# A change to a kernel

A Trainium2 kernel in raw Bass. Each change is traced through the code before it is run; then its result is given, and at the end why.

## The inputs

From the reference program:

~~~python
kernel_name = 'mk_decoder_preln_d1_seqx_r4_4c4cb6'
~~~

The reference program's inputs, by name, type and shape:

~~~text
x: float32 [4, 512, 512]
ctx_2048: float32 [4, 64, 512]
itok_Sx4_0_63: int32 [512, 4]
L0_attn_Wq: float32 [512, 1536]
L0_attn_Wk: float32 [512, 1536]
L0_attn_Wv: float32 [512, 3072]
L0_attn_conv_q: float32 [1536, 4]
L0_attn_conv_k: float32 [1536, 4]
L0_attn_conv_v: float32 [3072, 4]
L0_attn_Wb: float32 [512, 16]
L0_attn_Wa: float32 [512, 16]
L0_attn_A_log: float32 [16]
L0_attn_dt_bias: float32 [16]
L0_attn_Wg: float32 [512, 3072]
L0_attn_norm_weight: float32 [192]
L0_attn_Wo: float32 [3072, 512]
L0_xattn_desc_router: float32 [64, 512]
L0_xattn_W_q: float32 [512, 512]
L0_xattn_b_q: float32 [512]
L0_ffn_gate_w: float32 [2048, 512]
L0_ffn_gate_b: float32 [2048]
L0_ffn_val_w: float32 [2048, 512]
L0_ffn_val_b: float32 [2048]
L0_ffn_out_w: float32 [512, 2048]
L0_ffn_out_b: float32 [512]
~~~

## The kernel

This version passes the check below. Parts that the changes do not touch are left out, as marked.

~~~python
from contextlib import ExitStack
import numpy as np
import concourse.bass as bass
from concourse import mybir
P = 128
F32 = mybir.dt.float32
F16 = mybir.dt.float16
BF16 = mybir.dt.bfloat16
I32 = mybir.dt.int32
U32 = mybir.dt.uint32
ALU = mybir.AluOpType
ACT = mybir.ActivationFunctionType
AXX = mybir.AxisListType.X
ds = bass.ds
B, T, D = 4, 512, 512
H, DK, DV = 16, 96, 192
KC = D // P
NT = B * T // P
CH = T // P
HB = P // 2
LV = 6
QKV = 2 * DK + DV
NS = H * CH
FF = 4 * D
# ... lines 25 to 28 left out
LN_EPS, EPS = 1e-5, 1e-6
# ... lines 30 to 32 left out
N_W, N_C = 3, 16
N_J = N_W * N_C
TERN = N_J // 2 + 1
G_, BETA, EG, NEG = range(4)
# ... lines 37 to 39 left out
C_U, C_GT, C_ID = 0, P, 2 * P
# ... lines 41 to 44 left out
C_ALL = C_MK + 3
C_B = 16
# ... lines 47 to 50 left out
I_STRIDE = C_B * HB + C_B
# ... lines 52 to 67 left out
def over(ap, axis, n):
    a = ap.unsqueeze(axis)
    shape = list(a.shape)
    shape[axis] = n
    return a.broadcast_to(shape)
# ... lines 73 to 76 left out
def stage_norm_and_scalars(nc, io, keep):
    x_sb, hhi, hlo, sc, dec, cst, bank, M, cb = (keep[k] for k in ("x", "hhi", "hlo", "sc", "dec", "cst", "bank", "M", "cb"))
    with ExitStack() as ctx:
        def sb(name, shape, dt=F32):
            return ctx.enter_context(nc.sbuf_tensor("n_" + name, shape, dt))
        def sem(name):
            return ctx.enter_context(nc.semaphore("n_" + name))
# ... lines 84 to 119 left out
        stat = sem("stat")
# ... lines 121 to 296 left out
        self.p, self.pm = u % 2, (u + 1) % 2
# ... lines 298 to 300 left out
        self.project, self.turn, self.recur, self.output = project, turn, recur, output
# ... lines 302 to 310 left out
def stage_delta_rule(nc, io, keep):
    x_sb, hhi, hlo, sc, dec, cst, bank, gam, tern_in, tern_out, smv = (keep[k] for k in ("x", "hhi", "hlo", "sc", "dec", "cst", "bank", "gam", "tern", "tern_out", "smv"))
    with ExitStack() as ctx:
        def sb(name, shape, dt=F32):
            return ctx.enter_context(nc.sbuf_tensor("d_" + name, shape, dt))
        def sem(name):
            return ctx.enter_context(nc.semaphore("d_" + name))
        st = sb("st", [P, KC * DV + 2 * D])
# ... lines 319 to 329 left out
        yv = [sb(f"yv{q}", [P, 2, B, P]) for q in range(2)]
# ... lines 331 to 334 left out
        nsse = sb("nsse", [P, B])
        nrec = sb("nrec", [P, B])
        Dn = sb("Dn", [P, B])
# ... lines 338 to 357 left out
        X = sb("X", [P, B, HB])
        XT = sb("XT", [P, B, P])
        S = sb("S", [DK, B, DV])
        Q = sb("Q", [P, B, DV])
        Dl = sb("Dl", [P, B, DV])
        K2 = sb("K2", [P, B, DK])
        thg = sb("thg", [P, 2 * DV])
        gate = sb("gate", [P, B, DV])
# ... lines 366 to 372 stand in the diff
        ohl = sb("ohl", [P, B, 3, P], F16)
        onT = sb("onT", [P, 3, B, P], F16)
        idh = sb("idh", [P, P], F16)
        fw = sb("fw", [P, D])
        ft = sb("ft", [P, D], BF16)
        fsum = sb("fsum", [P, N_W, N_C])
        fall = sb("fall", [P, N_W])
        rgam = sb("rgam", [P, N_W])
        nround = sb("nround", [P, 1])
        ring = nc.dram_tensor("lt_blocks", (N_BLOCK * R_STRIDE,), F32).ap()
        img = [nc.dram_tensor(f"x_blocks{q}", (N_BLOCK * I_STRIDE,), F32).ap() for q in range(2)]
# ... lines 384 to 395 stand in the diff
        U = cst[:, C_U:C_U + P]
        held = keep["held"]
        def hold(eng, sem, value):
            eng.wait_ge(sem, value)
            if not isinstance(value, int):
                eng.sem_inc(held[str(eng.engine)], 1)
        def past(eng, name, value):
            if not isinstance(value, int):
                if eng.engine == nc.vector.engine:
                    eng.wait_ge(s[name], value)
                else:
                    hold(eng, s[name], value)
            elif value > 0:
                eng.wait_ge(s[name], value)
        @block.sync
        def _(sp):
            def load_a(h):
# ... lines 413 to 415 left out
                for name, at, w, lo, n in (("Wq", Q_AT, DK, 0, DK), ("Wv", V_AT, DV, 0, VM), ("Wk", K_AT, DK, 0, DK),
                                           ("Wv", VE_AT, DV, VM, DV - VM)):
                    src = io["L0_attn_" + name].rearrange("(k p) n -> p k n", p=P)
                    sp.dma_start(st_a[:, :, at:at + n], src[:, :, ds(h * w + lo, n)]).then_inc(s["st_a_in"], 16)
            nwt = io["L0_attn_norm_weight"].rearrange("(p one) -> p one", one=1)
            sp.dma_start(nw[:, 0:1], nwt[0:P]).then_inc(s["par_in"], 16)
            for h in range(2):
                sp.dma_start(nw[h * HB:(h + 1) * HB, 1:2], nwt[P:DV]).then_inc(s["par_in"], 16)
            cq, ck, cv = (io["L0_attn_conv_" + n].rearrange("(h c) k -> c h k", h=H) for n in "qkv")
            v0, v1 = P - DK, 2 * P - DK
            sp.dma_start(cw[0:DK, :, 0, :], cq).then_inc(s["par_in"], 16)
            sp.dma_start(cw[DK:P, :, 0, :], cv[0:v0]).then_inc(s["par_in"], 16)
            sp.dma_start(cw[:, :, 1, :], cv[v0:v1]).then_inc(s["par_in"], 16)
            sp.dma_start(cw[0:DK, :, 2, :], ck).then_inc(s["par_in"], 16)
            sp.dma_start(cw[DK:P, :, 2, :], cv[v1:DV]).then_inc(s["par_in"], 16)
            load_a(0)
            load_a(1)
            def load_go(k):
                hold(sp, s["wa_ready"], min(k + 2, H) if isinstance(k, int) else k + 2)
                sp.dma_start(st_g, io["L0_attn_Wg"].rearrange("(k p) n -> p k n", p=P)[:, :, ds(k * DV, DV)]).then_inc(s["st_g_in"], 16)
# ... lines 436 to 438 left out
            rows = ring.rearrange("(b x) -> b x", b=B)[:, 0:P * P].rearrange("b (p e) -> p b e", p=P)
# ... lines 440 to 462 left out
            def scatter(st):
# ... lines 464 to 471 left out
                for h in range(2):
                    hf, at = slice(h * HB, (h + 1) * HB), h * (HB // C_B) * I_STRIDE
# ... lines 474 to 492 left out
            sp.dma_start(XTb[:, :], io["cst"][0:N_BLOCK, C_IB:C_HOST]).then_inc(s["block_in"], 16)
# ... lines 494 to 496 left out
        def _(pool):
            def prepare():
# ... lines 499 to 502 left out
                nc.gpsimd.tensor_tensor(Y16[:, :, :, :, :].rearrange("p b u w e -> p b (u w e)"), over(ident[:, 0:HB], 1, B),
                                        over(ident[:, HB:P], 1, B), ALU.add).then_inc(s["const_ready"], 1)
                nc.gpsimd.tensor_copy(idh[:, :], ident).then_inc(s["const_ready"], 1)
                hold(pool, s["par_in"], 16 * 8)
                nc.gpsimd.tensor_scalar(cw[:, :, :, :], cw[:, :, :, :], 0.5 / SHW, None, ALU.mult).then_inc(s["const_ready"], 1)
                nc.gpsimd.tensor_scalar(nw[:, :], nw[:, :], SW, None, ALU.mult).then_inc(s["const_ready"], 1)
                nc.gpsimd.memset(nround[:, :], -ROUND).then_inc(s["const_ready"], 1)
            def exponents(n):
                past(pool, "dif_done", n)
# ... lines 512 to 518 stand in the diff
                past(pool, "E_ready", m + 1)
                hold(pool, s["kappa_done"], 4 * m + 2)
                past(pool, "PT_ready", m - 1)
                nc.gpsimd.tensor_tensor(Em[q][:, :, :], E[:, :, :], UB[:, :, :], ALU.mult).then_inc(s["Em_ready"], 1)
                past(pool, "V_ready", m)
                nc.gpsimd.tensor_tensor(kinv[:, :], sse[:, :], phalf[:, :], ALU.pow).then_inc(s["kappa_done"], 1)
            def values(m, q):
                hold(pool, s["kappa_done"], 4 * m + 3)
                past(pool, "tok_read", B * m + B)
                past(pool, "d_done", 2 * m - 2)
                for at, lo, hi in ((V_AT, 0, VM), (VE_AT, VM, DV)):
                    last = nc.gpsimd.tensor_tensor(V[q][:, :, lo:hi], tok[q][:, :, at:at + hi - lo], over(kinv[:, :], 2, hi - lo), ALU.mult)
                last.then_inc(s["V_ready"], 1)
            def step(st):
                n, m, c = st.n, st.n + 1, st.c
                if st.output:
                    past(pool, "ssq_done", B * n)
                    nc.gpsimd.tensor_scalar(ms[:, :], sso[:, :], NORM / DV, None, ALU.mult).then_inc(s["r_ready"], 1)
                    past(pool, "r_ready", 3 * n - 2)
                    nc.gpsimd.tensor_tensor(ms[:, :], ms[:, :], epsq[st.pm][:, :], ALU.add).then_inc(s["r_ready"], 1)
# ... lines 539 to 550 left out
                if st.turn:
# ... lines 552 to 557 left out
                    nc.gpsimd.tensor_scalar(epsq[st.pm][:, :], ss[:, :], EPS, EPS * DK * NORM, ALU.add, ALU.mult).then_inc(s["kappa_done"], 1)
# ... lines 559 to 563 left out
        def _(pe):
# ... lines 565 to 579 left out
                if part == parts - 1:
                    last.then_inc(s["proj_done"], 1)
            def to_tokens(st, i):
# ... lines 583 to 590 stand in the diff
                last.then_inc(s["tok_done"], 1)
            def exponent_sums(st):
                m = st.n + 1
                past(pe, "Gm_ready", m + 1)
                past(pe, "E_ready", m)
                past(pe, "O_ready", 2 * st.n)
                nc.tensor.matmul(bank[5][:, :], cst[:, C_GT:C_GT + P], Gm[:, :, :].rearrange("p b t -> p (b t)"),
# ... lines 598 to 612 stand in the diff
                    last = nc.tensor.matmul(bank[6][:, i * P:(i + 1) * P], key[:, i, :], key[:, i, :], start=True, stop=True)
                last.then_inc(s["key_done"], 1)
            def queries(st):
                n, key = st.n, yv[st.p][0:DK, 1, :, :]
                past(pe, "S_ready", B * n + B)
                past(pe, "silu_done", 3 * n + 2)
                for i in range(B):
                    last = nc.tensor.matmul(bank[7][:, i * P:(i + 1) * P], key[:, i, :], qT[st.c][0:DK, i, :], start=True, stop=True)
                last.then_inc(s["qk_done"], 1)
            half = (slice(0, HB), slice(HB, P))
            lev = bank[3]
# ... lines 624 to 627 left out
            def y_16(st):
                hold(pe, s["X_loaded"], 64 * st.n + 64)
# ... lines 630 to 680 left out
            def pair_of(st, done, pair, at, lhsT, rhs, rows=P, product=True):
                if not product:
                    pe.sem_inc(s[done], 1)
                    return
                for i in range(2):
                    e = 2 * pair + i
                    last = nc.tensor.matmul(bank[at][0:rows, i * DV:(i + 1) * DV], lhsT(e), rhs(e), start=True, stop=True)
                last.then_inc(s[done], 1)
            def turn_output(st, part):
                n = st.n
                past(pe, "low_ready", n)
                if part == 0 and st.turn:
                    past(pe, "LT_ready", B * n + 2 * B)
                if part == 1 and st.recur:
                    past(pe, "W_ready", B * n + 4)
                for e, g in enumerate(((0, 1), (2,))[part]):
# ... lines 697 to 700 left out
            def output(st, i):
                n = st.n
                if i == 0:
                    past(pe, "onT_ready", 2 * n)
                    past(pe, "wo_ready", st.k + 1 if st.c else st.k)
                if i < 2 and st.recur:
                    past(pe, "qs_read", B * n + 2 * i + 2)
                if i < 2 and st.c == 0:
                    past(pe, "gate_ready", 2 * n - 1 + i)
                wh, wl = wo[st.wn]
                terms = [(onT[:, 0, i, :], wh[:, 0, :]), (onT[:, 0, i, :], wl[:, 0, :]), (onT[:, 2, i, :], wh[:, 0, :]),
                         (onT[:, 1, i, :], wh[:, 1, :]), (onT[0:HB, 1, i, :], wl[0:HB, 1, :])]
                for e, (o, w) in enumerate(terms):
                    last = nc.tensor.matmul(bank[(4, 7, 6, 5)[i]][:, :], o, w, start=(e == 0), stop=(e == len(terms) - 1))
                last.then_inc(s["wo_done"], 1)
            def step(st):
                n, c = st.n, st.c
                key, qry = yv[st.p][0:DK, 1, :, :], qT[c]
                def proj(j, part=0, parts=1):
                    if st.project:
                        projection(st, j, part, parts)
# ... lines 722 to 731 stand in the diff
                    proj(1)
                    turn(2)
                    turn(3)
                    proj(2)
# ... lines 736 to 746 left out
                pair_of(st, "ks_done", 1, 5, lambda i: key[:, i, :], lambda i: S[:, i, :], product=c > 0)
                turn(0)
                y_32(st)
                proj(1, 0, 3)
                x_32(st)
                turn(1)
                proj(1, 1, 3)
                proj(1, 2, 3)
                y_join(st)
                past(pe, "W_ready", B * n + 2)
                pair_of(st, "qs_done", 0, 4, lambda i: qry[0:DK, i, :], lambda i: S[:, i, :], product=c > 0)
# ... lines 758 to 763 stand in the diff
                    turn_output(st, 0)
                    turn_output(st, 1)
                proj(2)
# ... lines 767 to 773 left out
                if st.turn:
                    past(pe, "LT_ready", B * n + 2 * B)
                pair_of(st, "d_done", 0, 6, lambda i: XT[:, i, :], lambda i: V[st.p][:, i, :])
                gates(st, 1, (0,))
                past(pe, "x_added", B * n)
                pair_of(st, "d_done", 1, 5, lambda i: XT[:, i, :], lambda i: V[st.p][:, i, :])
                gates(st, 1, (1,))
                past(pe, "D_ready", 2 * n + 1)
                pair_of(st, "pd_done", 0, 6, lambda i: PT[:, i, :], lambda i: Dl[:, i, :])
                past(pe, "D_ready", 2 * n + 2)
                pair_of(st, "pd_done", 1, 5, lambda i: PT[:, i, :], lambda i: Dl[:, i, :])
                if c < CH - 1:
# ... lines 786 to 794 stand in the diff
            def tap0(st, j):
                q, t = 3 * (st.n + 2) + j, ORDER[j]
                past(a, "silu_done", q - 1)
                past(a, "proj_done", q + 1)
                nc.scalar.activation(y[(st.p + j) % 2][:, :, :].rearrange("p b t -> p (b t)"), bank[(st.p + j) % 2][:, :], ACT.Copy,
                                     scale=cw[:, ds(st.kp, 1), t, 3]).then_inc(s["tap0_done"], 1)
            def tanh(st, j):
                q = 3 * (st.n + 2) + j
                past(a, "conv_done", 7 * q + 7)
                past(a, "silu_done", q)
# ... lines 805 to 812 left out
                nc.scalar.activation(wg[0][:, :, :], st_g[:, :, :], ACT.Copy, scale=SW).then_inc(s["wg_high"], 1)
            def high_o(k, q):
                a.wait_ge(s["st_o_in"], k * 48 + 48)
# ... lines 816 to 827 stand in the diff
                    nc.scalar.activation(fw[:, :], fw[:, :], ACT.Abs, accum_out=fsum[:, i // N_C, i % N_C:i % N_C + 1]).then_inc(s["fw_done"], 1)
                    return
                j = i - N_J
                a.wait_ge(s["gam_ready"], 1)
                nc.scalar.activation(fw[:, :], fw[:, :], ACT.Copy, scale=rgam[:, j // N_C:j // N_C + 1], bias=ROUND).then_inc(s["fw_done"], 1)
                a.wait_ge(s["fw_done"], N_J + 2 * j + 1)
                if j:
                    a.wait_ge(tern_out, 16 * j)
                nc.scalar.activation(ft[:, :], fw[:, :], ACT.Sign, bias=nround[:, 0:1]).then_inc(s["fw_done"], 1)
            def tokens(st, i):
                m = st.n + 1
                past(a, "tok_done", B * m + i + 1)
                if i == 0:
                    past(a, "V_ready", m - 1)
                    past(a, "K2_ready", B * st.n)
                nc.scalar.activation(tok[st.pm][:, i, :], bank[2][:, 0:QKV], ACT.Copy).then_inc(s["tok_read"], 1)
            def step(st):
                n = st.n
                def decay():
# ... lines 847 to 849 left out
                    nc.scalar.activation(E[:, :, :].rearrange("p b t -> p (b t)"), bank[5][:, :], ACT.Exp).then_inc(s["E_ready"], 1)
                lev, halves = bank[3], (slice(0, HB), slice(HB, P))
                def copy_x32():
# ... lines 853 to 855 left out
                    for h, hf in enumerate(halves):
                        for u in range(2):
                            at = h * HB + u * 32 + C_B
# ... lines 859 to 861 left out
                def copy_y32():
                    past(a, "yps_done", 3 * n + 2)
                    nc.scalar.activation(Y32[:, :, 0:32], lev[:, 3 * P:4 * P].rearrange("p (b e) -> p b e", b=B), ACT.Copy,
                                         scale=cst[:, C_MK + 2:C_MK + 3]).then_inc(s["Y_ready"], 1)
# ... lines 866 to 884 left out
                def read_qs(pair):
# ... lines 886 to 890 left out
                    for i in (2 * pair, 2 * pair + 1):
                        nc.scalar.activation(Q[:, i, :], bank[(4, 7)[pair]][:, (i % 2) * DV:(i % 2 + 1) * DV], ACT.Copy,
                                             scale=sc[:, EG, ds(n, 1), i]).then_inc(s["qs_read"], 1)
                def gate_tanh(pair):
                    past(a, "gate_done", 2 * n + pair + 1)
                    past(a, "gate_ready", 2 * n + pair)
                    nc.scalar.activation(thg[:, :], bank[(4, 7)[pair]][:, 0:2 * DV], ACT.Tanh, scale=0.5 / SHW).then_inc(s["gtanh_done"], 1)
                def read_d(pair):
                    past(a, "d_done", 2 * n + pair + 1)
                    past(a, "su_done", 2 * n)
                    nc.scalar.activation(Dl[:, 2 * pair:2 * pair + 2, :].rearrange("p b v -> p (b v)"), bank[6 - pair][:, 0:2 * DV],
                                         ACT.Copy).then_inc(s["D_ready"], 1)
# ... lines 903 to 909 stand in the diff
                        nc.scalar.activation(junk[:, i, :], O[:, i, :], ACT.Square, accum_out=sso[:, i:i + 1]).then_inc(s["ssq_done"], 1)
                def high():
                    past(a, "on_ready", B * n)
                    past(a, "onT_done", 2 * n - 2)
                    nc.scalar.activation(ohl[:, :, :, :].rearrange("p b g t -> p b (g t)")[:, :, 0:DV], on[:, :, :],
# ... lines 915 to 921 left out
                def jobs(place):
                    for i in done_jobs(st, place):
                        ternary(i)
                def heads(place):
                    if place == 0 and st.c == 0 and st.recur:
                        high_g(st.k)
                    if place == 0 and st.c == CH - 2 and st.k + 2 < H:
                        high_a(st.k + 2, st.ws)
# ... lines 930 to 936 stand in the diff
                                 (P_, lambda: tap0(st, 2)), (P_, lambda: tanh(st, 1)), (True, lambda: heads(1)), (T_, lambda: jobs(1)), (R_, lambda: gate_tanh(0)),
                                 (R_, lambda: read_d(0)), (R_, lambda: read_d(1)), (T_, turn_block), (P_, lambda: tanh(st, 2)),
                                 (R_, lambda: gate_tanh(1)), (R_, squares)):
                    if go:
                        what()
# ... lines 942 to 945 left out
        def _(v):
# ... lines 947 to 960 left out
            def conv(st, j, tap):
                q, t = 3 * (st.n + 2) + j, ORDER[j]
                if tap == 1:
                    v.wait_ge(s["tap0_done"], q + 1)
                else:
                    v.wait_ge(s["conv_done"], 7 * q + tap - 1)
                yy, pp = y[(st.p + j) % 2], bank[(st.p + j) % 2][:, :].rearrange("p (b t) -> p b t", b=B)
                nc.vector.scalar_tensor_tensor(out=yy[:, :, tap:], in0=pp[:, :, 0:P - tap], scalar=cw[:, ds(st.kp, 1), t, 3 - tap],
                                               in1=yy[:, :, tap:], op0=ALU.mult, op1=ALU.add).then_inc(s["conv_done"], 1)
                if tap < 3:
                    return
                if st.cp:
                    old = tail[st.pm][:, t, :, :]
                    for back in (1, 2, 3):
                        v.wait_ge(s["conv_done"], 7 * q + 2 + back)
                        nc.vector.scalar_tensor_tensor(out=yy[:, :, 0:back], in0=old[:, :, 3 - back:], scalar=cw[:, ds(st.kp, 1), t, 3 - back],
                                                       in1=yy[:, :, 0:back], op0=ALU.mult, op1=ALU.add).then_inc(s["conv_done"], 1)
                nc.vector.tensor_copy(tail[st.p][:, t, :, :], pp[:, :, P - 3:]).then_inc(s["conv_done"], 1 if st.cp else 4)
            def silu(st, j):
                q, t = 3 * (st.n + 2) + j, ORDER[j]
                v.wait_ge(s["tanh_done"], q + 1)
                v.wait_ge(s["conv_done"], 7 * q + 7)
                if t == 0:
                    past(v, "qs_done", 2 * st.n - 2)
                    dst = qT[st.cp][:, :, :]
                else:
# ... lines 987 to 993 stand in the diff
            def step(st):
                n, m, c = st.n, st.n + 1, st.c
                def y16():
                    v.wait_ge(s["yps_done"], 3 * n + 1)
                    for u in range(2):
                        here = slice(u * C_B, (u + 1) * C_B)
                        last = nc.vector.scalar_tensor_tensor(out=Y16[:, :, u, 0, :], in0=bank[3][:, 0:P].rearrange("p (b e) -> p b e", b=B)[:, :, here],
                                                              scalar=cst[:, C_MK + u:C_MK + u + 1],
# ... lines 1002 to 1024 stand in the diff
                def recursion(i):
                    past(v, "rec_done", 13 * m + i)
                    mul, add = ALU.mult, ALU.add
# ... lines 1028 to 1031 left out
                    elif i < 5:
                        corner, a, b = square(XTb, 2, 0, 2), square(XTb, 2, 0, 0)[:, :, 0, 1:2], square(XTb, 2, 2, 2)[:, :, 0, :]
                        M = square(Lb, 2, 0, 2)
# ... lines 1035 to 1057 left out
                def w_pair(pair):
                    v.wait_ge(s["ks_done"], 2 * n + pair + 1)
                    v.wait_ge(s["V_ready"], n + 1)
                    if c == 0:
                        v.sem_inc(s["W_ready"], 2)
                        return
                    for i in (2 * pair, 2 * pair + 1):
                        nc.vector.scalar_tensor_tensor(out=V[st.p][:, i, :], in0=bank[4 + pair][:, (i % 2) * DV:(i % 2 + 1) * DV],
                                                       scalar=sc[:, NEG, ds(n, 1), i], in1=V[st.p][:, i, :],
                                                       op0=ALU.mult, op1=ALU.add).then_inc(s["W_ready"], 1)
                def gate_pair(pair):
                    v.wait_ge(s["gtanh_done"], 2 * n + pair + 1)
                    nc.vector.scalar_tensor_tensor(out=gate[:, 2 * pair:2 * pair + 2, :].rearrange("p b v -> p (b v)"), in0=thg[:, :],
                                                   scalar=1.0, in1=bank[(4, 7)[pair]][:, 0:2 * DV], op0=ALU.add, op1=ALU.mult).then_inc(s["gate_ready"], 1)
                def out_pair(pair):
                    v.wait_ge(s["pd_done"], 2 * n + pair + 1)
                    v.wait_ge(s["qs_read"], B * n + 2 * pair + 2)
                    past(v, "ssq_done", B * n)
                    two = slice(2 * pair, 2 * pair + 2)
                    if c == 0:
                        nc.vector.tensor_copy(O[:, two, :].rearrange("p b v -> p (b v)"), bank[6 - pair][:, 0:2 * DV]).then_inc(s["O_ready"], 1)
                        return
# ... lines 1080 to 1088 stand in the diff
                                                       in1=E[:, i, :], op0=ALU.mult, op1=ALU.mult).then_inc(s["LT_ready"], 1)
                def products():
                    v.wait_ge(s["Em_ready"], n + 1)
                    v.wait_ge(s["qk_done"], n + 1)
                    past(v, "pd_done", 2 * n)
                    nc.vector.tensor_tensor(PT[:, :, :].rearrange("p b t -> p (b t)"), bank[7][:, :],
                                            Em[st.p][:, :, :].rearrange("p b t -> p (b t)"), ALU.mult).then_inc(s["PT_ready"], 1)
                def state():
                    for i in range(B):
                        if i % 2 == 0:
# ... lines 1099 to 1105 stand in the diff
                def norms():
                    v.wait_ge(s["sq_done"], m + 1)
                    past(v, "kappa_done", 4 * m)
                    nc.vector.tensor_reduce(ss[:, :], sq[:, :, :], AXX, ALU.add).then_inc(s["ss_done"], 1)
                def gated():
                    v.wait_ge(s["r_ready"], 3 * n)
                    v.wait_ge(s["O_ready"], 2 * n)
                    v.wait_ge(s["gate_ready"], 2 * n)
# ... lines 1114 to 1117 left out
                def low():
# ... lines 1119 to 1122 left out
                    nc.vector.tensor_tensor(flat[:, :, DV:2 * P], on[:, :, P:DV], flat[:, :, P:DV], ALU.subtract).then_inc(s["low_ready"], 1)
                def add_x(i):
                    v.wait_ge(s["wo_done"], B * (n - 1) + i + 1)
                    xs = x_sb[:, i * CH + (c - 1) % CH, :]
                    nc.vector.scalar_tensor_tensor(out=xs, in0=bank[(4, 7, 6, 5)[i]][:, :], scalar=1.0 / (SO * SW), in1=xs,
                                                   op0=ALU.mult, op1=ALU.add).then_inc(s["x_added"], 1)
                def token_stats():
                    if n == NS - 2:
                        v.wait_ge(s["fw_done"], 3 * N_J)
                    for at in {NS - 2: (0, 1), NS - 1: (2,), NS: (3,)}[n]:
                        for i in range(B):
                            v.wait_ge(s["x_added"], B * (NS - 4 + at) + i + 1)
                            past(v, "aggr", B * at)
                            nc.vector.bn_stats(fw[:, i * 6:i * 6 + 6], x_sb[:, i * CH + at, :]).then_inc(s["stat"], 1)
                        for i in range(B):
                            v.wait_ge(s["stat"], B * at + i + 1)
                            nc.vector.bn_aggr(smv[:, i * CH + at, :], fw[:, i * 6:i * 6 + 6]).then_inc(s["aggr"], 1)
                P_, T_, R_, O_ = st.project, st.turn, st.recur, st.output
                def rec(i):
                    return T_, lambda: recursion(i)
                if n == TERN - 1:
                    v.wait_ge(s["fw_done"], N_J)
                    nc.vector.tensor_reduce(fall[:, :], fsum[:, :, :], AXX, ALU.add).then_inc(s["fsum_ready"], 1)
                def lows(place):
                    if place == 0 and c == 0 and st.recur:
                        low_g(st.k)
                    if place == 1 and c == 0 and st.recur:
# ... lines 1150 to 1164 stand in the diff
            v.wait_ge(s["const_ready"], 8)
            low_a(0, 0)
            v.wait_ge(s["block_in"], 48)
            all_steps(step)
def stage_sets(nc, io, keep):
    x_sb, cst, bank, ffn_mv, M, cb, smv, gam = (keep[k] for k in ("x", "cst", "bank", "ffn_mv", "M", "cb", "smv", "gam"))
    with ExitStack() as ctx:
        def sb(name, shape, dt=F32):
            return ctx.enter_context(nc.sbuf_tensor("s_" + name, shape, dt))
        def sem(name):
            return ctx.enter_context(nc.semaphore("s_" + name))
# ... lines 1176 to 1198 left out
        rows = nc.dram_tensor("gate_rows", (3, FF), BF16).ap()
# ... lines 1200 to 1203 left out
        ident = cst[:, C_ID:C_ID + P]
# ... lines 1205 to 1237 left out
        def _(pe):
            def turn(c):
# ... lines 1240 to 1305 left out
        def _(v):
# ... lines 1307 to 1330 left out
            def finish(c):
                v.wait_ge(s["w0_ready"], c + 1)
                def add(i):
# ... lines 1334 to 1337 left out
                def stat(i):
# ... lines 1339 to 1373 left out
def stage_ffn(nc, io, keep):
    x_sb, cst, bank, mv, gam = (keep[k] for k in ("x", "cst", "bank", "ffn_mv", "gam"))
    wgT, wvT, woT, grow, vb, ob = (keep[k] for k in ("wgT", "wvT", "woT", "grow", "vb", "ob"))
    NH, FB, HF = FF // P, FF // 512, FF // 2
    with ExitStack() as ctx:
        def sb(name, shape, dt=F32):
            return ctx.enter_context(nc.sbuf_tensor("f_" + name, shape, dt))
        def sem(name):
            return ctx.enter_context(nc.semaphore("f_" + name))
# ... lines 1383 to 1408 left out
        def past(eng, sem, value):
            if value > 0:
                eng.wait_ge(sem, value)
# ... lines 1412 to 1419 left out
        def _(pool):
# ... lines 1421 to 1425 left out
            def split(t):
                scale = g4[t % 2][:, 2:3]
                pool.wait_ge(s["hn_ready"], t + 1)
                past(pool, s["hT_done"], t)
                nc.gpsimd.tensor_copy(s6[:, 0:3], scale.broadcast_to([P, 3])).then_inc(s["split_link"], 1)
                pool.wait_ge(s["split_link"], 4 * t + 1)
                nc.gpsimd.tensor_tensor(s2[:, :], scale.broadcast_to([P, 2]), s6[:, 0:2], ALU.subtract).then_inc(s["split_link"], 1)
                pool.wait_ge(s["split_link"], 4 * t + 2)
                nc.gpsimd.tensor_copy(s6[:, 3:5], s2[:, :]).then_inc(s["split_link"], 1)
                pool.wait_ge(s["split_link"], 4 * t + 3)
                nc.gpsimd.tensor_tensor(s6[:, 5:6], s2[:, 0:1], s6[:, 3:4], ALU.subtract).then_inc(s["split_link"], 1)
            def product(t, f):
# ... lines 1438 to 1453 left out
        def _(a):
# ... lines 1455 to 1464 left out
            def silu(t, f):
                fsl = slice(f * 512, (f + 1) * 512)
                if f == 0:
                    a.wait_ge(s["fs_ready"], 2 * t + 2)
                    past(a, s["aq_ready"], 2 * (t - 1))
                a.wait_ge(s["gate_done"], t * FB + f + 1)
                nc.scalar.activation(zg[t % 2][:, fsl], bank[f % 2][:, :], ACT.Silu, scale=fs[t % 3][:, 0:1]).then_inc(s["silu_ready"], 1)
# ... lines 1472 to 1643 left out
def build(nc, io):
    with ExitStack() as ctx:
        keep = {
            "x": ctx.enter_context(nc.sbuf_tensor("x", [P, NT, D], F32)),
            "cst": ctx.enter_context(nc.sbuf_tensor("cst", [P, C_ALL], F32)),
            "M": ctx.enter_context(nc.sbuf_tensor("M", [P, KC, NSET], F32)),
            "cb": ctx.enter_context(nc.sbuf_tensor("cb", [P, CH, NSET], F32)),
            "smv": ctx.enter_context(nc.sbuf_tensor("smv", [P, NT, 2], F32)),
            "gam": ctx.enter_context(nc.sbuf_tensor("gam", [P, N_W], F32)),
            "bank": [ctx.enter_context(nc.psum_tensor(f"bank{i}", [P, 512], F32)) for i in range(8)],
        }
        keep["held"] = {str(e.engine): ctx.enter_context(nc.semaphore(name + "_held"))
                        for name, e in (("pe", nc.tensor), ("act", nc.scalar), ("pool", nc.gpsimd), ("sp", nc.sync))}
        keep["tern_out"] = ctx.enter_context(nc.semaphore("tern_out"))
        keep["ffn_in"] = ctx.enter_context(nc.semaphore("ffn_in"))
        keep["tern"] = [nc.dram_tensor(f"ternary{w}", (P, N_C, D), BF16).ap() for w in range(N_W)]
        with ExitStack() as attn:
            keep["hhi"] = attn.enter_context(nc.sbuf_tensor("hhi", [P, KC, B * T], F16))
            keep["hlo"] = attn.enter_context(nc.sbuf_tensor("hlo", [P, KC, B * T], F16))
            keep["sc"] = attn.enter_context(nc.sbuf_tensor("sc", [P, 4, NS, B], F32))
            keep["dec"] = attn.enter_context(nc.sbuf_tensor("dec", [P, NS, B], F32))
            stage_norm_and_scalars(nc, io, keep)
            stage_delta_rule(nc, io, keep)
        for name, shape, dt in (("wgT", [P, KC, FF], BF16), ("wvT", [P, KC, FF], BF16), ("woT", [P, N_C, D], BF16),
                                ("grow", [6, FF], BF16), ("vb", [P, FF], F32), ("ob", [P, D], F32)):
            keep[name] = ctx.enter_context(nc.sbuf_tensor(name, shape, dt))
        keep["ffn_mv"] = ctx.enter_context(nc.sbuf_tensor("ffn_mv", [P, NT, 2], F32))
# ... lines 1671 to 1675 left out
def kernel(**inputs):
# ... lines 1677 to 1682 left out
    for name in _INS:
        a = _np.ascontiguousarray(inputs[name])
        arrays[f"in_{name}_dram"] = a
        io[name] = nc.dram_tensor(f"in_{name}_dram", a.shape, _mybir.dt.from_np(a.dtype), kind="ExternalInput").ap()
    for name in ("gate_w", "val_w", "out_w"):
        a = _np.ascontiguousarray(_np.asarray(inputs[f"L0_ffn_{name}"]).T)
        arrays[f"turned_{name}"] = a
        io[name + "T"] = nc.dram_tensor(f"turned_{name}", a.shape, _mybir.dt.from_np(a.dtype), kind="ExternalInput").ap()
    a = _np.ascontiguousarray(_np.asarray(inputs["L0_xattn_desc_router"]).T)
    arrays["turned_router"] = a
    io["routerT"] = nc.dram_tensor("turned_router", a.shape, _mybir.dt.from_np(a.dtype), kind="ExternalInput").ap()
    arrays["shape_constants"] = shape_constants()
    io["cst"] = nc.dram_tensor("shape_constants", arrays["shape_constants"].shape, _mybir.dt.float32, kind="ExternalInput").ap()
    io["out"] = nc.dram_tensor("out_0_dram", (B, T, D), _mybir.dt.float32, kind="ExternalOutput").ap()
# ... lines 1697 to 1699 left out
~~~

## The check

Each version is built for the chip and then run in the instruction-level simulator with its race detector on. The run must end, and the outputs must be finite and agree with the reference within bounds. A version can fail by a data race, a semaphore race, a deadlock, NaN or inf, wrong values, a read of memory that it has not written, or a refusal by the build. The simulator fills memory that was never written with NaN and refuses most reads of bytes that still belong to an earlier tile.

## Change 1, to the kernel above

~~~diff
--- before.py
+++ after.py
@@ -366,7 +366,7 @@
         O = sb("O", [P, B, DV])
         on = sb("on", [P, B, DV])
         junk = sb("junk", [P, B, DV])
-        ksq = junk[0:DK, :, :].rearrange("p b v -> p (b v)")[:, 0:B * P].rearrange("p (b t) -> p b t", b=B)
+        diag = junk[:, :, :].rearrange("p b v -> p (b v)")[:, 0:B * P].rearrange("p (b t) -> p b t", b=B)
         sso = sb("sso", [P, B])
         ms = sb("ms", [P, B])
         rn = sb("rn", [P, B])
@@ -384,12 +384,12 @@
         names = """par_in st_a_in st_g_in st_o_in wa_high wg_high
             const_ready wa_ready wg_ready wo_ready
             proj_done tap0_done conv_done tanh_done silu_done tok_done tok_read sq_done ss_done kappa_done V_ready
-            Gm_ready dif_done E_ready Em_ready ksq_done key_done Dn_ready qk_done LT_ready PT_ready
+            Gm_ready dif_done E_ready Em_ready key_done Dn_ready qk_done LT_ready PT_ready
             L_moved rec_done Xb_ready X_stored X_loaded block_in
             ks_done qs_done W_ready qs_read yps_done Y16_ready Y_ready xps_done X_ready x21_done XT_ready
             gate_done gtanh_done gate_ready d_done D_ready pd_done O_ready K2_ready su_done S_ready
             ssq_done r_ready on_ready high_ready low_ready wo_high onT_done onT_ready wo_done x_added
-            fw_in fw_done fsum_ready gam_ready stat aggr""".split()
+            fw_in fw_done fsum_ready fgam_done gam_ready stat aggr""".split()
         s = {name: sem(name) for name in names}
         block = ctx.enter_context(nc.Block())
         ident = cst[:, C_ID:C_ID + P]
@@ -512,7 +512,7 @@
                 nc.gpsimd.tensor_tensor(Gm[:, :, :], over(U, 1, B),
                                         over(sc[:, G_, ds(n, 1), :].squeeze(1), 2, P), ALU.mult).then_inc(s["Gm_ready"], 1)
             def key_decay(m, q):
-                hold(pool, s["Dn_ready"], 3 * m + 3)
+                hold(pool, s["Dn_ready"], 5 * m + 5)
                 past(pool, "Em_ready", m)
                 nc.gpsimd.tensor_tensor(UB[:, :, :], over(cst[:, C_NU:C_NU + P], 1, B), over(Dn[:, :], 2, P), ALU.mult).then_inc(s["kappa_done"], 1)
                 nc.gpsimd.tensor_scalar(sse[:, :], nsse[:, :], -1.0, None, ALU.mult).then_inc(s["kappa_done"], 1)
@@ -583,8 +583,13 @@
                 m = st.n + 1
                 if i == 0:
                     past(pe, "silu_done", 3 * m + 3)
-                    past(pe, "Dn_ready", 3 * m + 1)
                 past(pe, "tok_read", B * m + i)
+                if i == 0 and st.n == TERN - 1:
+                    past(pe, "fsum_ready", 1)
+                    for e, at in enumerate((C_U, C_GT)):
+                        last = nc.tensor.matmul(bank[2][:, 3 * P + 8:3 * P + 8 + N_W], cst[:, at:at + P], fall[:, :], start=(e == 0), stop=(e == 1))
+                    last.then_inc(s["fgam_done"], 1)
+                    past(pe, "fsum_ready", 2)
                 for t in range(3):
                     src = qT[(st.c + 1) % CH][:, i, :] if t == 0 else yv[st.pm][:, t - 1, i, :]
                     last = nc.tensor.transpose(bank[2][:, t * P:(t + 1) * P], src, ident)
@@ -598,15 +603,7 @@
                                  start=True, stop=True).then_inc(s["dif_done"], 1)
             def keys(st):
                 m, key = st.n + 1, yv[st.pm][0:DK, 1, :, :]
-                past(pe, "tok_read", B * m)
-                hold(pe, s["ksq_done"], m + 1)
-                if st.n == TERN - 1:
-                    past(pe, "fsum_ready", 1)
-                    for e, at in enumerate((C_U, C_GT)):
-                        nc.tensor.matmul(bank[2][:, 3 * P + 8:3 * P + 8 + N_W], cst[:, at:at + P], fall[:, :], start=(e == 0), stop=(e == 1))
-                for i in range(B):
-                    last = nc.tensor.matmul(bank[2][:, 3 * P + i:3 * P + i + 1], ksq[:, i, :], cst[0:DK, C_U + P - 1:C_U + P], start=True, stop=True)
-                last.then_inc(s["key_done"], 1)
+                past(pe, "silu_done", 3 * m + 1)
                 past(pe, "LT_ready", B * m)
                 past(pe, "O_ready", 2 * st.n - 1)
                 for i in range(B):
@@ -722,10 +719,12 @@
                 def turn(i):
                     if st.turn:
                         to_tokens(st, i)
-                proj(0)
+                proj(0, 0, 3)
                 if st.turn:
+                    keys(st)
                     exponent_sums(st)
-                    keys(st)
+                proj(0, 1, 3)
+                proj(0, 2, 3)
                 if not st.recur:
                     turn(0)
                     turn(1)
@@ -758,6 +757,7 @@
                 turn(2)
                 x_join(st)
                 past(pe, "PT_ready", n + 1)
+                past(pe, "gate_ready", 2 * n)
                 pair_of(st, "qs_done", 1, 7, lambda i: qry[0:DK, i, :], lambda i: S[:, i, :], product=c > 0)
                 turn(3)
                 if st.output:
@@ -786,9 +786,9 @@
                     past(pe, "gate_ready", 2 * n + 1)
                     past(pe, "K2_ready", B * n + B)
                 pair_of(st, "su_done", 0, 4, lambda i: K2[:, i, :], lambda i: Dl[:, i, :], rows=DK, product=c < CH - 1)
-                if c < CH - 1:
-                    past(pe, "gate_ready", 2 * n + 2)
-                pair_of(st, "su_done", 1, 7, lambda i: K2[:, i, :], lambda i: Dl[:, i, :], rows=DK, product=c < CH - 1)
+                if st.turn:
+                    past(pe, "tok_read", B * n + 2 * B)
+                pair_of(st, "su_done", 1, 2, lambda i: K2[:, i, :], lambda i: Dl[:, i, :], rows=DK, product=c < CH - 1)
             all_steps(step)
         @block.scalar
         def _(a):
@@ -816,12 +816,6 @@
                 past(a, "wo_done", B * CH * (k - 1))
                 for i in range(2):
                     nc.scalar.activation(wo[q][0][:, i, :], st_o[:, i, :], ACT.Copy, scale=nw[:, i:i + 1]).then_inc(s["wo_high"], 1)
-            def key_squares(st):
-                m = st.n + 1
-                past(a, "silu_done", 3 * m + 1)
-                past(a, "key_done", 2 * m - 1)
-                past(a, "ssq_done", B * st.n)
-                nc.scalar.activation(ksq[:, :, :], yv[st.pm][0:DK, 1, :, :], ACT.Square).then_inc(s["ksq_done"], 1)
             def ternary(i):
                 a.wait_ge(s["fw_in"], 16 * (i + 1))
                 if i < N_J:
@@ -903,7 +897,7 @@
                 def squares():
                     past(a, "ssq_done", B * n)
                     past(a, "r_ready", 3 * n)
-                    past(a, "key_done", 2 * n + 3 if st.turn else 2 * n + 1)
+                    past(a, "Dn_ready", 5 * n + 7 if st.turn else 0)
                     for i in range(B):
                         if i % 2 == 0:
                             past(a, "O_ready", 2 * n + i // 2 + 1)
@@ -930,7 +924,7 @@
                     if place == 1 and st.c == CH - 1 and st.k + 1 < H:
                         high_o(st.k + 1, 1 - st.wk)
                 P_, T_, R_, O_ = st.project, st.turn, st.recur, st.output
-                for go, what in ((T_, lambda: key_squares(st)), (P_, lambda: tap0(st, 0)), (T_, decay), (True, lambda: heads(0)), (T_, lambda: jobs(0)), (R_, copy_x32), (T_, lambda: tokens(st, 0)),
+                for go, what in ((T_, decay), (P_, lambda: tap0(st, 0)), (True, lambda: heads(0)), (T_, lambda: jobs(0)), (R_, copy_x32), (T_, lambda: tokens(st, 0)),
                                  (R_, copy_y32), (P_, lambda: tanh(st, 0)), (R_, copy_x64), (T_, lambda: tokens(st, 1)), (O_, high), (P_, lambda: tap0(st, 1)),
                                  (R_, copy_yj), (R_, lambda: read_qs(0)), (T_, lambda: tokens(st, 2)), (R_, join), (R_, lambda: read_qs(1)),
                                  (T_, lambda: tokens(st, 3)), (O_, lambda: read_onT(0)), (O_, lambda: read_onT(1)),
@@ -987,7 +981,7 @@
                     past(v, "tok_done", B * (st.n + 1))
                     past(v, "qk_done", st.n + 1 if st.recur else 0)
                     past(v, "ks_done", 2 * st.n + 2 if st.recur else 0)
-                    past(v, "ksq_done", st.n + 1)
+                    past(v, "key_done", st.n + 1)
                     dst = yv[st.p][:, t - 1, :, :]
                 nc.vector.scalar_tensor_tensor(out=dst, in0=th[:, :, :], scalar=1.0, in1=y[(st.p + j) % 2][:, :, :],
                                                op0=ALU.add, op1=ALU.mult).then_inc(s["silu_done"], 1)
@@ -1002,23 +996,25 @@
                                                               in1=cst[:, C_IE:C_IE + P].rearrange("p (b e) -> p b e", b=B)[:, :, here],
                                                               op0=ALU.mult, op1=ALU.add)
                     last.then_inc(s["Y16_ready"], 1)
-                def keyscale(i):
-                    if i == 0:
-                        v.wait_ge(s["key_done"], 2 * m + 1)
-                        past(v, "kappa_done", 4 * m - 2)
-                        nc.vector.tensor_scalar(nsse[:, :], bank[2][:, 3 * P:3 * P + B], EPS, -1.0, ALU.add, ALU.mult).then_inc(s["Dn_ready"], 1)
-                        if n == TERN - 1:
-                            nc.vector.tensor_scalar(gam[:, :], bank[2][:, 3 * P + 8:3 * P + 8 + N_W], 1.0 / (FF * D), 1e-5,
-                                                    ALU.mult, ALU.max).then_inc(s["fsum_ready"], 1)
-                    elif i == 1:
-                        v.wait_ge(s["Dn_ready"], 3 * m + 1)
-                        nc.vector.reciprocal(nrec[:, :], nsse[:, :]).then_inc(s["Dn_ready"], 1)
-                        if n == TERN - 1:
-                            v.wait_ge(s["fsum_ready"], 2)
-                            nc.vector.reciprocal(rgam[:, :], gam[:, :]).then_inc(s["gam_ready"], 1)
-                    else:
-                        v.wait_ge(s["Dn_ready"], 3 * m + 2)
-                        nc.vector.tensor_tensor(Dn[:, :], nrec[:, :], sc[:, BETA, ds(m, 1), :].squeeze(1), ALU.mult).then_inc(s["Dn_ready"], 1)
+                def keyscale():
+                    v.wait_ge(s["key_done"], m + 1)
+                    past(v, "ssq_done", B * n)
+                    nc.vector.tensor_tensor(diag, bank[6][:, :].rearrange("p (b t) -> p b t", b=B), over(ident, 1, B), ALU.mult).then_inc(s["Dn_ready"], 1)
+                    v.wait_ge(s["Dn_ready"], 5 * m + 1)
+                    nc.vector.tensor_reduce(nrec[:, :], diag, AXX, ALU.add).then_inc(s["Dn_ready"], 1)
+                    v.wait_ge(s["Dn_ready"], 5 * m + 2)
+                    past(v, "kappa_done", 4 * m - 2)
+                    nc.vector.tensor_scalar(nsse[:, :], nrec[:, :], EPS, -1.0, ALU.add, ALU.mult).then_inc(s["Dn_ready"], 1)
+                    v.wait_ge(s["Dn_ready"], 5 * m + 3)
+                    nc.vector.reciprocal(nrec[:, :], nsse[:, :]).then_inc(s["Dn_ready"], 1)
+                    v.wait_ge(s["Dn_ready"], 5 * m + 4)
+                    nc.vector.tensor_tensor(Dn[:, :], nrec[:, :], sc[:, BETA, ds(m, 1), :].squeeze(1), ALU.mult).then_inc(s["Dn_ready"], 1)
+                def magnitudes():
+                    v.wait_ge(s["fgam_done"], 1)
+                    nc.vector.tensor_scalar(gam[:, :], bank[2][:, 3 * P + 8:3 * P + 8 + N_W], 1.0 / (FF * D), 1e-5,
+                                            ALU.mult, ALU.max).then_inc(s["fsum_ready"], 1)
+                    v.wait_ge(s["fsum_ready"], 2)
+                    nc.vector.reciprocal(rgam[:, :], gam[:, :]).then_inc(s["gam_ready"], 1)
                 def square(tile, w, row, col):
                     t = tile[:, :]
                     return bass.AP(tensor=t.tensor, offset=t.offset + row * C_B + col, ap=[list(t.ap[0]), [2 * w * (C_B + 1), C_B // (2 * w)], [C_B, w], [1, w]])
@@ -1080,9 +1076,8 @@
                     nc.vector.tensor_tensor(O[:, two, :].rearrange("p b v -> p (b v)"), bank[6 - pair][:, 0:2 * DV],
                                             Q[:, two, :].rearrange("p b v -> p (b v)"), ALU.add).then_inc(s["O_ready"], 1)
                 def masked():
-                    v.wait_ge(s["Dn_ready"], 3 * m + 3)
+                    v.wait_ge(s["Dn_ready"], 5 * m + 5)
                     v.wait_ge(s["E_ready"], m + 1)
-                    v.wait_ge(s["key_done"], 2 * m + 2)
                     past(v, "yps_done", 3 * m - 3)
                     for i in range(B):
                         nc.vector.scalar_tensor_tensor(out=LT[st.pm][:, i, :], in0=bank[6][:, i * P:(i + 1) * P], scalar=Dn[:, i:i + 1],
@@ -1099,7 +1094,7 @@
                             v.wait_ge(s["su_done"], 2 * n + i // 2 + 1)
                         if c < CH - 1:
                             nc.vector.scalar_tensor_tensor(out=S[:, i, :], in0=S[:, i, :], scalar=dec[0:DK, ds(n, 1), i],
-                                                           in1=bank[(4, 7)[i // 2]][0:DK, (i % 2) * DV:(i % 2 + 1) * DV],
+                                                           in1=bank[(4, 2)[i // 2]][0:DK, (i % 2) * DV:(i % 2 + 1) * DV],
                                                            op0=ALU.mult, op1=ALU.add).then_inc(s["S_ready"], 1)
                         elif i % 2 == 1:
                             nc.vector.memset(S[:, i - 1:i + 1, :], 0.0).then_inc(s["S_ready"], 2)
@@ -1150,15 +1145,14 @@
                         low_o(st.k, st.wk)
                     if place == 1 and c == CH - 2 and st.k + 2 < H:
                         low_a(st.k + 2, st.ws)
-                for go, what in ((P_, lambda: conv(st, 0, 1)), (T_, lambda: keyscale(0)), (T_, lambda: keyscale(1)), (T_, lambda: keyscale(2)),
-                                 (T_, masked), (R_, y16), (P_, lambda: conv(st, 0, 2)), (R_, products), (P_, lambda: conv(st, 0, 3)),
-                                 (R_, lambda: w_pair(0)), (R_, lambda: w_pair(1)), (True, lambda: lows(0)), (P_, lambda: silu(st, 0)), (O_, gated), rec(0), rec(1),
+                for go, what in ((T_, keyscale), (T_, masked), (R_, y16), (P_, lambda: conv(st, 0, 1)), (P_, lambda: conv(st, 0, 2)), (R_, products), (P_, lambda: conv(st, 0, 3)),
+                                 (R_, lambda: w_pair(0)), (R_, lambda: w_pair(1)), (n == TERN - 1, magnitudes), (True, lambda: lows(0)), (P_, lambda: silu(st, 0)), (O_, gated), rec(0), rec(1),
                                  rec(2), rec(3), (O_, low), (P_, lambda: conv(st, 1, 1)), (P_, lambda: conv(st, 1, 2)), rec(4),
                                  (P_, lambda: conv(st, 1, 3)), rec(5), (T_, norms), rec(6), (True, lambda: lows(1)), (P_, lambda: silu(st, 1)), rec(7),
                                  (O_, lambda: add_x(0)), rec(8), (O_, lambda: add_x(1)), rec(9), (P_, lambda: conv(st, 2, 1)), rec(10),
                                  (O_, lambda: add_x(2)), rec(11), (O_, lambda: add_x(3)), (n >= NS - 2, token_stats), rec(12), (P_, lambda: conv(st, 2, 2)),
                                  (R_, lambda: gate_pair(0)), (P_, lambda: conv(st, 2, 3)), (P_, lambda: silu(st, 2)),
-                                 (R_, lambda: gate_pair(1)), (R_, lambda: out_pair(0)), (R_, lambda: out_pair(1)), (R_, state)):
+                                 (R_, lambda: out_pair(0)), (R_, lambda: out_pair(1)), (R_, state), (R_, lambda: gate_pair(1))):
                     if go:
                         what()
             nc.vector.memset(S[:, :, :], 0.0).then_inc(s["S_ready"], B)
~~~

### Trace

1. Hunks in order.
 - `ksq` becomes `diag`, a [128, B, 128] view of `junk`.
 - `ksq_done` is dropped and `fgam_done` added.
 - `key_decay` waits `Dn_ready` 5m+5 instead of 3m+3.
 - `to_tokens` loses its `Dn_ready` wait and gains the magnitude matmuls in bank 2 at `n == TERN - 1`.
 - `keys` loses the squares matmuls and writes only bank 6.
 - PE `step` runs `keys` and then `exponent_sums` after the first third of `proj(0)`.
 - A `gate_ready` 2n wait is added before the second `qs` pair.
 - The second `su` pair moves from bank 7 to bank 2, with a `tok_read` wait in place of `gate_ready` 2n+2.
 - ACT `key_squares` is removed, the `squares` wait is changed, and `decay` runs before `tap0`.
 - `silu` waits `key_done` n+1.
 - `keyscale` becomes five chained operations, with `magnitudes` separate.
 - `masked` drops one wait, and `state` reads bank 2 for i = 2, 3.
 - The vector order changes: `keyscale` and `masked` come first, and `gate_pair(1)` goes last, after `state`.

2. Do the new counts agree? Step n has m = n+1. `keys` now increments `key_done` once, so step n = -1 leaves 1 and `keyscale` waits m+1 = 1. At n = 10, m = 11, `keyscale` waits 12, which is that step's own increment. The `keyscale` chain adds five to `Dn_ready`, reaching 5m+5 = 5 at m = 0, 60 at m = 11 and 320 at m = 63 (n = 62). `key_decay` and `masked` wait exactly that.

3. `diag` shares bytes with `junk`. Before writing, `keyscale` waits `ssq_done` B·n, which is every square through step n-1. `squares` then waits `Dn_ready` 5n+7 = 5m+2, the increment of the reduction that last reads `diag`. Both directions are ordered. B·P = 512 columns fit in B·DV = 768.

4. Is the arithmetic the same? The diagonal of the key product in bank 6 is the sum of squares over 96 rows, which is what the ones-column matmul gave. The multiply has one PSUM input and an SBUF identity, which is legal for VectorE. Each dependent VectorE read has a `Dn_ready` wait, as the Trainium skill's VectorE page requires for a same-engine read after write.

5. Removing `key_squares` took away its `silu_done` 3m+1 wait, and `keys` now has it. `silu` used `ksq_done` n+1 to protect `yv`; `key_done` n+1 means `keys` of step n-1 has finished reading that buffer. Bank 6 is rewritten after `LT_ready` B·m and `O_ready` 2n-1, so the previous `masked` and the previous `out_pair(0)` are done.

6. Magnitudes: TERN = 25, so n = 24 and c = 0. PE waits `fsum_ready` 1 and `tok_read`, writes bank 2, then waits `fsum_ready` 2. The vector reaches `magnitudes` after `w_pair(1)`; PE issues the second `ks` pair before `turn(0)`, so that dependency is already fed. `fgam_done` then releases the vector, whose increment releases PE. No cycle shows in the printed lines. The body of `done_jobs` is left out, but a `ternary` waiting `gam_ready` in `jobs(0)` would sit behind `decay` and `tap0`, which are already issued.

7. Bank 2 for `su`: 2·DV = 384 columns fit. Before writing, PE waits `tok_read` B·n+2B, so all four copies of that step are finished. `state` waits `su_done` before reading. The next transposes must follow `S_ready`; `queries` waits `past(pe, "S_ready", B * n + B)`, though its call site is in the omitted lines, presumably ahead of `turn(0)`. At n = 23, c = 3 and there is no `su` product ahead of the magnitude matmuls.

8. Does the vector reorder keep bank 7 safe? `gate_pair(1)` reads `bank[(4, 7)[pair]][:, 0:2 * DV]`, that is bank 7 columns 0 to 383. Before the change the vector ran it ahead of `state`, so an `S_ready` increment from `state` came after that read. Now the tail is `out_pair(0)`, `out_pair(1)`, `state`, `gate_pair(1)`.

9. The next writer of bank 7 is `queries` of the following step: `bank[7][:, i * P:(i + 1) * P]`, all 512 columns. It waits only `S_ready` B·n+B and `silu_done` 3n+2. Take n = 6: `S_ready` 28 is reached when `state` of step 5 ends, and `silu_done` 20 is older. `gate_pair(1)` of step 5 supplies `gate_ready` 12 and is still to run.

10. Does another PE wait cover it? The second `su` pair used to wait `gate_ready` 2n+2 at c < 3; that wait is gone. In step 6, `keys` waits `silu_done` 22, `LT_ready` 28 and `O_ready` 11; `exponent_sums` waits `O_ready` 12 plus Pool and ACT counts. All the vector counts come from work ahead of `gate_pair(1)`. The printed `y_16` wait, `X_loaded` 448, concerns the triangular blocks built earlier.

11. The new `past(pe, "gate_ready", 2 * n)` stands before the second `qs` pair, after `past(pe, "PT_ready", n + 1)`. `products` needs `qk_done`, so `queries` has already written bank 7 by then. The wait is one writer too late, and `PT_ready` already implied it.

12. The call of `queries` lies in the lines left out at 736 to 746. A wait there on vector work of the same step, such as one on `Y16_ready`, could order the pair; none is printed. With `output`, the `gate_ready` 2n wait at c = 0 protects bank 7 for its own matmul and also comes after `queries` wherever there is a recurrence.

13. Weighing: counts, `diag`, bank 6 and the magnitude exchange close. What stays open is PE's `queries` writing bank 7 beside the VectorE read in `gate_pair(1)`. The PSUM page of the Trainium skill calls a matmul write and a VectorE read of one bank and quadrant at once a collision, and no printed semaphore separates them. It would be met at the first step following a recurrence step. The forecast is a data race, tempered by the omitted call site.

Verdict before the run: it fails with a data race (chance of passing: 36 in 100).

### Result

The version failed with a data race.

~~~text
PsumBankConflict: PSUM bank conflict (core 0): PE WRITE(bank7) and the earlier DVE READ(bank7) both use PSUM bank 7, partitions 0-31, and nothing orders them: the earlier instruction is DVE instruction #221 and engine PE is only synchronized with DVE instructions through #220.
Prior Instruction I-27263 : DVE TensorScalarPtr wait:S[d_gtanh_done]>=2 out=[dt.float32@d_gate_set+384:[[768, 128], [1, 384]]] in=[dt.float32@d_thg_set:[[384, 128], [1, 384]], 1, dt.float32@bank7_set:[[512, 128], [1, 384]]] op0=AluOpType.add reverse0=False op1=AluOpType.mult reverse1=False apply_transpose=False is_tensor_scalar_addr=False is_scalar_tensor_tensor=True is_tensor_tensor_scan=False negate_second_output=False  update:S[d_gate_ready]++1
Current Instruction I-4783 :  PE Matmult wait:S[d_silu_done]>=5 out=[dt.float32@bank7_set:[[512, 128], [1, 128]]] in=[dt.float32@d_qT1_set:[[512, 96], [1, 128]], dt.float32@d_yv1_set+512:[[1024, 96], [1, 128]]] start_tensor_calc=True stop_tensor_calc=True tile_size=(128, 128) tile_position=(0, 0) 
~~~

## Trying a fix

Steps 8 to 11 found this: `silu_done` 5 makes the matmul `queries` at n = 1, and `gtanh_done` 2 makes DVE #221 `gate_pair(1)` of step 0. PE needs `gate_ready` 2 there, so the misplaced `gate_ready` 2n wait has to move into `queries`.

~~~diff
--- before.py
+++ after.py
@@ -613,4 +613,5 @@
                 n, key = st.n, yv[st.p][0:DK, 1, :, :]
                 past(pe, "S_ready", B * n + B)
+                past(pe, "gate_ready", 2 * n)
                 past(pe, "silu_done", 3 * n + 2)
                 for i in range(B):
@@ -758,5 +759,4 @@
                 x_join(st)
                 past(pe, "PT_ready", n + 1)
-                past(pe, "gate_ready", 2 * n)
                 pair_of(st, "qs_done", 1, 7, lambda i: qry[0:DK, i, :], lambda i: S[:, i, :], product=c > 0)
                 turn(3)
~~~

With `gate_ready` 2n ahead of its matmuls, `queries` follows the last read of bank 7 by the previous step. That `gate_pair(1)` needs only tanh work and gates issued in its own step, so the wait closes no cycle. The second `qs` pair stays covered through `qk_done` and `PT_ready`. The run stopped at n = 1, so the transposes into bank 2 that follow a `su` pair and the magnitude exchange at n = 24 remain untested and are the main risk. Chance of passing: 73 in 100.

The patched version passed the check.

The run confirms the `gate_ready` 2n wait in `queries` and, without isolating either, that bank 2 and the magnitude exchange pass the check; nothing ran on a chip. It cures the fault, giving up any overlap of `queries` with `gate_pair(1)`. "needs only tanh work and gates" is false: `out_pair` and `state` precede it in the vector queue, needing `pd_done` and `su_done`; PE issues that work in the earlier step too, so the wait still closes no cycle. The removal was optional. With recurrence, `output`'s c = 0 `gate_ready` wait was redundant already, since `PT_ready` n+1 implies it.

## Why change 1 failed

The deciding rule is in the message and on the Trainium skill's PSUM page: TensorE and VectorE may not use one bank and quadrant together. Before the change `gate_pair(1)` preceded `state`, so `S_ready` covered the bank 7 read, and at c < 3 the `gate_ready` 2n+2 wait did too. A chip can be harmed: `PSUM_COLLISION`, or gate sums overwritten before they are read.

The trace in hindsight. The forecast was right, and for the reported cause. Steps 8, 9 and 11 decided it and hold: the late read, the `S_ready` count supplied too early, and the new wait one writer late. Step 9's counts for n = 6 recompute to 28, 20 and 12, and the run failed at the first step after a recurrence step, as step 13 expected.

Step 12 left open whether an unseen wait at the call site of `queries` orders the pair; the message settles that none does. Step 7's placement of `queries` ahead of `turn(0)` was a guess from left-out lines, and step 6 rested partly on the omitted `done_jobs`. The patched version keeps bank 2 and the magnitude exchange as they were, and passes.

To carry over. When a reader of a PSUM bank is moved behind the instruction whose semaphore releases that bank's next writer, find the first instruction of another engine that uses that bank and quadrant afterwards and check that it waits on the reader or on something ordered after the reader; a wait before a later one is too late.
